# A change to a kernel

A Trainium2 kernel in raw Bass. Each change is traced through the code before it is run; then its result is given, and at the end why.

## The inputs

The reference program's inputs, by name, type and shape:

~~~text
x: float32 [8, 128, 512]
itok_B_2_6: int32 [8]
itok_Bx16_0_63: int32 [8, 16]
itok_B_207_1644: int32 [8]
condB_codebook: float32 [8]
itok_B_3_7: int32 [8]
L0_cond_W_gate: float32 [1376, 512]
L0_cond_W_up: float32 [1376, 512]
L0_cond_W_down: float32 [512, 1376]
L0_cond_A_gate: float32 [1, 16, 16, 512]
L0_cond_B_gate: float32 [1, 16, 1376, 16]
L0_cond_A_up: float32 [1, 16, 16, 512]
L0_cond_B_up: float32 [1, 16, 1376, 16]
L0_cond_A_down: float32 [1, 16, 16, 1376]
L0_cond_B_down: float32 [1, 16, 512, 16]
L1_cond_Wq: float32 [4096, 512]
L1_cond_Wk: float32 [1024, 512]
L1_cond_Wv: float32 [1024, 512]
L1_cond_Wo: float32 [512, 4096]
L1_cond_q_norm_w: float32 [128]
L1_cond_k_norm_w: float32 [128]
L1_cond_k_cache: float32 [64, 32, 8, 128]
L1_cond_v_cache: float32 [64, 32, 8, 128]
L2_cond_weight: float32 [512, 512]
L2_cond_scale_log: float32 [512, 4, 1]
L2_cond_lora_A: float32 [64, 512]
L2_cond_lora_B: float32 [512, 64]
L3_cond_weight: float32 [8, 512, 512]
~~~

## The kernel

This version passes the check below. Parts that the changes do not touch are left out, as marked.

~~~python
from contextlib import ExitStack
import numpy as np
import concourse.bass as bass
from concourse import mybir
F32 = mybir.dt.float32
F32R = mybir.dt.float32r
BF16 = mybir.dt.bfloat16
I32 = mybir.dt.int32
ALU = mybir.AluOpType
ACT = mybir.ActivationFunctionType
AX_X = mybir.AxisListType.X
P = 128
B, T, HID = 8, 128, 512
C = HID // P
F = 1376
FC = 11
FTAIL = F - (FC - 1) * P
RANK = 16
HALF = 4
HT = HALF * T
FP = FC * P
CH = FC + 1
D, HQ, HK = 128, 32, 8
REP = HQ // HK
NPP, PSIZE = 16, 32
L = NPP * PSIZE
LC = L // P
# ... lines 28 to 30 left out
QW = REP * D
QKV = QW + 2 * D
# ... lines 33 to 37 left out
SCALE = 1.0 / float(np.sqrt(D))
# ... lines 39 to 47 left out
class Unit:
    def __init__(self, turn, k):
        self.turn, self.k = turn, k
    def __add__(self, n):
        return Unit(self.turn, self.k + n)
    def exists(self):
        return self.turn is not None or 0 <= self.k < UNITS
    def back(self, n):
        return self.turn is not None or self.k >= n
    def new_head(self):
        return self.k % B == 0 and self.exists() and (self.turn is not None or self.k > 0)
    @property
    def seq(self):
        return self.k % B
    @property
    def head(self):
        return self.k // B if self.turn is None else self.turn + self.k // B
    def count(self, per, n):
        return self.k * per + n if self.turn is None else self.turn * (B * per) + (self.k * per + n)
    def heads(self, per, n):
        return (self.k // B) * per + n if self.turn is None else self.turn * per + ((self.k // B) * per + n)
def run_steps(engine, step):
    for k in range(DEPTH):
        step(Unit(None, k))
    with engine.Fori(0, HK - 1) as turn:
        for k in range(DEPTH, DEPTH + B):
            step(Unit(turn, k))
    for k in range(UNITS - B + DEPTH, UNITS + DEPTH - 1):
        step(Unit(None, k))
def staged(u, kind, c):
    n = c // 2 + 1 + (2 if kind == "out" else 0)
    return u.heads(4 * 16, 16 * n)
# ... lines 80 to 83 left out
def cond_resid_kernel(nc, ins, out):
    ctx = ExitStack()
    with ctx:
# ... lines 87 to 92 left out
        k_pages = dram("k_pages", (B, L, HK, D))
        v_pages = dram("v_pages", (B, L, HK, D))
        w2_dram = dram("w2_dram", (P, C, HID))
        sc0 = ctx.enter_context(nc.psum_tensor("sc0", [P, 2, 512], F32))
        sc1 = ctx.enter_context(nc.psum_tensor("sc1", [P, 2, 512], F32))
        ring0 = ctx.enter_context(nc.psum_tensor("ring0", [P, 512], F32))
        ring1 = ctx.enter_context(nc.psum_tensor("ring1", [P, 512], F32))
        o_ps = ctx.enter_context(nc.psum_tensor("o_ps", [P, 512], F32))
        proj_ps = ctx.enter_context(nc.psum_tensor("proj_ps", [P, 512], F32))
        score_ps = [sc0, sc1]
        ring = [ring0, ring1]
        gate_ps = [sc0[:, 0, :], sc0[:, 1, :]]
        up_ps = [sc1[:, 0, :], sc1[:, 1, :]]
        seq_ps = [o_ps[:, :], proj_ps[:, :], sc0[:, 0, :], sc1[:, 0, :]]
        down_ps = [o_ps[:, :], proj_ps[:, :]]
        x_sb = keep("x_sb", [P, B, HID])
        rope_tab = keep("rope_tab", [P, 4, B, D])
        mask = keep("mask", [P, B, KEYS], BF16)
        ident = keep("ident", [P, P])
        half_neg = keep("half_neg", [P, 8])
        idx = keep("idx", [1, B * NPP + 2 * B], I32)
# ... lines 114 to 127 stand in the diff
        blk = l0_sb("blk", [P, 2 * HT], BF16)
        tb_h = l0_sb("tb_h", [P, 3, HT], F32R)
        tb_l = l0_sb("tb_l", [P, 3, HT], F32R)
        e_sb = l0_sb("e_sb", [P, 2, HT])
        wd_raw = l0_sb("wd_raw", [P, 3, HID])
        lbd = l0_sb("lbd", [P, HID])
        wd_h = l0_sb("wd_h", [P, 2, HID], F32R)
        wd_l = l0_sb("wd_l", [P, 2, HID], F32R)
        prep = l0_sb("prep", [P, 9, HID])
        l2a = l0_sb("l2a", [LORA2, HID])
        l2b = l0_sb("l2b", [LORA2, HID])
        small = l0_sb("small", [P, 40])
        len_i = l0_sb("len_i", [P, B], I32)
        pos_i = l0_sb("pos_i", [P, B], I32)
        nw = l0_sb("nw", [P, 3, D])
        key_i = e_sb[:, 1, :].bitcast(I32)
        tb_raw = e_sb[:, 0, :]
        xT_raw = x_sb[:, HALF:, :]
        l0.close()
# ... lines 147 to 165 stand in the diff
        sq_k = l1_sb("sq_k", [P, D])
        q_cos = l1_sb("q_cos", [P, QW])
        q_sin = l1_sb("q_sin", [P, QW])
        k_cos = l1_sb("k_cos", [P, D])
        k_sin = l1_sb("k_sin", [P, D])
        qTh = l1_sb("qTh", [P, 2, QW], F32R)
        qTl = l1_sb("qTl", [P, 2, QW], F32R)
        kTh = l1_sb("kTh", [P, 2, KEYS], F32R)
        kTl = l1_sb("kTl", [P, 2, KEYS], F32R)
        p_sb = l1_sb("p_sb", [P, 6, KEYS])
        pTh = l1_sb("pTh", [P, KC, QW], F32R)
        pTl = l1_sb("pTl", [P, KC, QW], F32R)
        oTh = l1_sb("oTh", [P, QW], F32R)
        oTl = l1_sb("oTl", [P, QW], F32R)
        var = l1_sb("var", [P, 2, 8])
        rstd = l1_sb("rstd", [P, 2, 8])
        top = l1_sb("top", [P, 8])
        bias = l1_sb("bias", [P, 8])
        total = l1_sb("total", [P, 8])
        inv = l1_sb("inv", [P, 8])
# ... lines 186 to 189 left out
        w2 = l2_sb("w2", [P, C, HID])
        w3 = l2_sb("w3", [P, 2, C, HID])
# ... lines 192 to 195 left out
        ident_set iota_set blk_set const_set w2_put w2_in w2_ready delta delta_copied scale_exp w2_loaded
        t_done gate_up exp_g ln_g sigmoid gated lad_used down x1_added
        step_done ang_ready sin_ready rope_ready mask_ready x1T x1h x1l wqkv_h wqkv_l wo_h wo_l
        q_done kv_done q_copied k_copied q_sq k_sq q_ss k_ss q_var k_var q_pow k_pow
# ... lines 200 to 203 left out
        S = {n: sem(n) for n in names}
# ... lines 205 to 209 left out
        stage_in = [sem(f"stage_in_{n}") for n in range(2)]
# ... lines 211 to 214 left out
        def w_count(q):
            whole, n = divmod(q, CH)
            if q % 2 == 0:
                return (whole * (B + CH // 2 - 1) + B + n // 2) * 16
            return (whole * (CH // 2) + n // 2 + 1) * 16
        def wd_block(q):
            whole, n = divmod(q, CH)
            return whole * FC + n
        def wd_source(q):
            return lbd[:, :] if q % CH == FC else wd_raw[:, wd_block(q) % 3, :]
# ... lines 225 to 229 left out
        def _(sp):
            def load(dst, src, s):
                sp.dma_start(dst, src).then_inc(s, 16)
            load(idx[:, 0:B * NPP], ins["pages"].rearrange("(a b) n -> a (b n)", a=1), S["idx_in"])
            load(idx[:, B * NPP:B * NPP + B], ins["ad0"].rearrange("(a b) -> a b", a=1), S["idx_in"])
            load(idx[:, B * NPP + B:], ins["ad3"].rearrange("(a b) -> a b", a=1), S["idx_in"])
            load(xT_raw, ins["xT"][:, :, 0:HT], S["xT_in"])
            sp.wait_ge(S["idx_in"], 48)
            def adapter(b):
                return sp.value_load(idx[0:1, B * NPP + b:B * NPP + b + 1], min_val=0, max_val=15)
            def load_w(q):
                hf, n = divmod(q, CH)
                if q >= 2:
                    sp.wait_ge(S["w_lo"], q - 1)
# ... lines 244 to 249 left out
                if m == FC - 1:
                    sp.wait_ge(S["w_zero"], hf + 1)
# ... lines 252 to 255 left out
            def load_wd(q):
                hf, n = divmod(q, CH)
                r = wd_block(q)
                if r >= 3:
                    before = r - 3
                    sp.wait_ge(S["wd_lo"], before // FC * CH + before % FC + 1)
                if n == FC - 1:
                    sp.wait_ge(S["wd_zero"], hf + 1)
                load(wd_raw[0:rows(n), r % 3, :], ins["WdT"][n * P:n * P + rows(n), :], wd_in[r % 3])
            copied = [0]
            def copy_keys(many):
                for n in range(copied[0], min(copied[0] + many, B * NPP)):
                    b, j = divmod(n, NPP)
                    pg = sp.value_load(idx[0:1, n:n + 1], min_val=0, max_val=63)
                    load(k_pages[b, j * PSIZE:(j + 1) * PSIZE, :, :].rearrange("s h d -> s (h d)"),
                         ins["k_cache"][bass.ds(pg, 1), :, :, :].rearrange("a s h d -> (a s) (h d)"), k_page_in[b])
                copied[0] += many
# ... lines 273 to 276 left out
            sp.wait_ge(S["xl_set"], C)
            load(xT_raw, ins["xT"][:, :, HT:], S["xT_in"])
            load(x_sb[:, 0:HALF, :], ins["x"][0:HALF].rearrange("b t n -> t b n"), x_in[0])
            for b in range(B):
                load(lbd[b * RANK:(b + 1) * RANK, :],
                     ins["BdT"][bass.ds(adapter(b), 1), :, :].rearrange("a r f -> (a r) f"), S["lbd_in"])
            for q in range(4, CH):
                load_w(q)
                copy_keys(5)
            for n in range(3):
                load_wd(n)
            load_w(CH)
            load_w(CH + 1)
            for n in range(3, FC):
                load_wd(n)
                copy_keys(1)
            sp.wait_ge(S["xl_set"], 2 * C)
            load(x_sb[:, HALF:, :], ins["x"][HALF:].rearrange("b t n -> t b n"), x_in[1])
# ... lines 295 to 304 stand in the diff
            def load_k(u):
                if u.turn is None and u.k < B or u.turn is not None:
                    sp.wait_ge(k_page_in[u.seq], NPP * 16)
                if u.turn is not None or u.k >= 1:
                    sp.wait_ge(S["kcT"], u.count(1, 0))
                sp.dma_start(k_raw[:, :, :], of_head(k_pages, u)).then_inc(k_load, 16)
            def load_v(u):
                if u.turn is None and u.k < B or u.turn is not None:
                    sp.wait_ge(v_page_in[u.seq], NPP * 16)
                if u.turn is not None or u.k >= 1:
                    sp.wait_ge(S["vl_set"], u.count(1, 0))
                sp.dma_start(v_raw[:, :, :], of_head(v_pages, u)).then_inc(v_load, 16)
            def load_wqkv(u, c):
                sp.dma_start(stage[:, c % 2, :],
                             ins["Wqkv"][bass.ds(u.head, 1), :, c, :].rearrange("a p n -> (a p) n")
                             ).then_inc(stage_in[c % 2], 16)
            def load_wo(u, h):
                sp.dma_start(stage[:, h % 2, 0:HID],
# ... lines 323 to 340 stand in the diff
                        sp.wait_ge(S["wqkv_l"], u.heads(C, h + 3))
                    else:
                        sp.wait_ge(S["wo_l"], u.heads(REP, h - 1))
                    load_wo(u, h)
            def load_in(u, c):
                if u.new_head():
                    if c < 2:
                        sp.wait_ge(S["wo_l"], (u + -1).heads(REP, c + 3))
                    else:
                        sp.wait_ge(S["wqkv_l"], u.heads(C, c - 1))
                    load_wqkv(u, c)
            def step(u):
                load_out(u + -3, 3)
                load_out(u + -1, 0)
                if u.exists() and (u.turn is not None or u.k > 0):
                    load_k(u)
                load_in(u + 4, 0)
                load_out(u + -1, 1)
                if (u + -1).exists() and (u.turn is not None or u.k > 1):
                    load_v(u + -1)
# ... lines 361 to 364 left out
            run_steps(sp, step)
            sp.wait_ge(S["kv_done"], UNITS)
            load(w2[:, :, :], w2_dram, S["w2_loaded"])
            for b in range(B):
                if b >= 2:
                    sp.wait_ge(S["l3_done"], b - 1)
                a = sp.value_load(idx[0:1, B * NPP + B + b:B * NPP + B + b + 1], min_val=0, max_val=7)
                load(w3[:, b % 2, :, :], ins["W3T"][bass.ds(a, 1), :, :, :].rearrange("a p c n -> (a p) c n"), w3_load[b % 2])
            for b in range(B):
                sp.wait_ge(S["x4_added"], b + 1)
                load(out[b, :, :], x_sb[:, b, :], S["stored"])
            sp.wait_ge(S["stored"], 16 * B)
        @block.gpsimd
        def _(pool):
            pool.dma_start(len_i[:, :], ins["lens"].partition_broadcast(P)).then_inc(S["len_in"], 16)
            pool.dma_start(nw[:, 2, 0:D // 2], ins["inv_freq"].partition_broadcast(P)).then_inc(S["nw_in"], 16)
# ... lines 381 to 403 left out
            for b in range(B):
                n = B * NPP + b
# ... lines 406 to 412 left out
            def copy_values(first, last):
                for n in range(first, last):
                    b, j = divmod(n, NPP)
# ... lines 416 to 422 left out
            for g in range(C):
                if g:
                    pool.wait_ge(S["w2_put"], 16 * g)
                pool.dma_start(prep[:, 0, :], ins["W2T"][:, g, :]).then_inc(S["w2_in"], 16)
                pool.dma_start(prep[:, 1, :], ins["slT"][g, :].partition_broadcast(P)).then_inc(S["w2_in"], 16)
                copy_values(g * 2 * NPP, (g + 1) * 2 * NPP)
                pool.wait_ge(S["w2_ready"], g + 1)
                pool.dma_start(w2_dram[:, g, :], prep[:, 0, :]).then_inc(S["w2_put"], 16)
            def split_v(u):
# ... lines 432 to 434 left out
                pool.tensor_tensor(vl[:, u.k % 2, :, :], v_raw[:, :, :], vh[:, u.k % 2, :, :].bitcast(F32), ALU.subtract
                                   ).then_inc(S["vl_set"], 1)
            def turn_and_norm(u):
# ... lines 438 to 452 left out
                if u.back(1):
# ... lines 454 to 458 left out
                if u.back(2):
# ... lines 460 to 463 left out
                if u.back(2):
# ... lines 465 to 474 left out
        def _(act_e):
# ... lines 476 to 479 left out
            def group_scale(g):
# ... lines 481 to 483 left out
                act_e.activation(prep[:, 2, :], ring[1][:, :], ACT.Copy).then_inc(S["delta_copied"], 1)
                act_e.wait_ge(S["w2_in"], 32 * (g + 1))
                act_e.activation(prep[:, 1, :], prep[:, 1, :], ACT.Exp).then_inc(S["scale_exp"], 1)
            def split_x(hf):
                act_e.wait_ge(S["xT_in"], 16 * (hf + 1))
                if hf:
                    act_e.wait_ge(S["gate_up"], 2 * FC)
                for c in range(C):
                    act_e.activation(xT_h[:, c, :], xT_raw[:, c, :], ACT.Copy).then_inc(S["xh_set"], 1)
            def split_w(q):
                hf, n = divmod(q, CH)
                act_e.wait_ge(w_in[q % 2], w_count(q))
                if n == 0:
                    if hf:
                        act_e.wait_ge(S["gate_up"], 2 * (hf * FC - 1))
                    for k in range(2):
                        i = act_e.activation(w_h[:, q % 2, k, 0:C, :].rearrange("p c (b r) -> p b c r", b=B),
                                             lora_factors(q % 2)[:, k, :, :, :], ACT.Copy)
# ... lines 502 to 504 left out
                if m == 0:
                    if hf:
                        act_e.wait_ge(S["gate_up"], 2 * hf * FC)
                elif m == 1:
                    act_e.wait_ge(S["t_done"], 2 * hf + 2)
                else:
                    act_e.wait_ge(S["gate_up"], 2 * (hf * FC + m - 1))
                if q == 1:
                    act_e.wait_ge(S["lb_in"], B * 16)
                act_e.activation(w_h[:, q % 2, :, 0:C, :], w_blocks(q % 2), ACT.Copy)
                act_e.activation(w_h[:, q % 2, :, C, :], lb[:, :, m * P:(m + 1) * P], ACT.Copy).then_inc(S["w_hi"], 1)
            def high_t(hf, k):
                act_e.wait_ge(S["t_masked"], 3 * hf + k + 1)
                act_e.activation(tb_h[:, k, :], tb_raw, ACT.Copy).then_inc(S["t_hi"], 1)
            def high_act(n):
                act_e.wait_ge(S["act_f"], n + 1)
                if n == FC:
                    act_e.wait_ge(S["down"], HALF)
                act_e.activation(act_h[:, n % FC, :], e_sb[:, n % 2, :], ACT.Copy).then_inc(S["act_hi"], 1)
                if n == 0:
                    act_e.wait_ge(S["lad_in"], 2 * B * 16)
                if n >= 2:
                    act_e.wait_ge(S["lad_used"], n - 1)
                act_e.activation(lad_h[:, n % 2, :].rearrange("p (b r) -> p b r", b=B), lad[:, :, n % FC, :], ACT.Copy
                                 ).then_inc(S["lad_hi"], 1)
            def split_wd(q):
                if q % CH == FC:
                    act_e.wait_ge(S["lbd_in"], 16 * B)
                else:
                    act_e.wait_ge(wd_in[wd_block(q) % 3], 16 * (wd_block(q) // 3 + 1))
# ... lines 535 to 540 stand in the diff
                n = B * NPP + b
                a = act_e.value_load(idx[0:1, n:n + 1], min_val=0, max_val=15)
                act_e.dma_start(lb[b * RANK:(b + 1) * RANK, :, 0:F],
                                ins["BguT"][bass.ds(a, 1), :, :, :].rearrange("a r k f -> (a r) k f")).then_inc(S["lb_in"], 16)
                if b == 3:
                    split_x(0)
            split_w(0)
            split_w(1)
            high_t(0, 0)
            high_t(0, 1)
            sines()
            for hf in range(2):
                for m in range(FC):
                    n = hf * FC + m
                    if m < FC - 1:
                        split_w(hf * CH + m + 2)
                    act_e.wait_ge(S["gate_up"], 2 * n + 1)
                    if n >= 2:
# ... lines 559 to 561 left out
                    if n == 1:
                        act_e.wait_ge(S["key_copied"], 1)
                    e = e_sb[:, n % 2, :]
                    act_e.activation(e, gate_ps[n % 2], ACT.Exp, scale=-1.0).then_inc(S["exp_g"], 1)
                    if m:
                        high_act(n - 1)
                    act_e.wait_ge(S["exp_g"], n + 1)
                    act_e.activation(e, e, ACT.Ln, bias=1.0).then_inc(S["ln_g"], 1)
                    act_e.wait_ge(S["ln_g"], n + 1)
                    act_e.activation(e, e, ACT.Exp, scale=-1.0).then_inc(S["sigmoid"], 1)
                    if m == 3:
                        group_scale(2 * hf)
                high_act(hf * FC + FC - 1)
                split_wd(hf * CH)
                split_wd(hf * CH + 1)
                high_t(hf, 2)
                for k in range(2, CH):
# ... lines 579 to 584 stand in the diff
                    if hf == 0 and k == 7:
                        split_w(CH + 1)
                        high_t(1, 0)
                        high_t(1, 1)
            for b in range(B):
# ... lines 590 to 605 stand in the diff
            def new_wo(u, h):
                if u.new_head():
                    split_wo(u, h)
            def exp(u, h):
                if not u.exists():
                    return
                act_e.wait_ge(S["biased"], u.count(REP, h + 1))
                if h == 0 and u.back(1):
                    act_e.wait_ge(S["inverted"], u.count(REP, 0))
                act_e.activation(p_sb[:, p_slot(u, h), :], p_sb[:, p_slot(u, h), :], ACT.Exp, bias=bias[:, h:h + 1],
                                 scale=rstd[:, u.k % 2, h:h + 1], accum_out=total[:, h:h + 1]
                                 ).then_inc(S["exped"], 1)
            def normalise(u, h):
                if not u.exists():
                    return
                act_e.wait_ge(S["inverted"], u.count(REP, h + 1))
                act_e.activation(p_sb[:, p_slot(u, h), :], p_sb[:, p_slot(u, h), :], ACT.Copy,
                                 scale=inv[:, h:h + 1]).then_inc(S["normed_s"], 1)
            def high_pt(u, c):
# ... lines 625 to 627 left out
                if u.back(1):
                    act_e.wait_ge(S["pv"], u.count(KC, c + 1 - KC))
                act_e.activation(pTh[:, c, :], ring[c % 2][:, :], ACT.Copy).then_inc(S["pth"], 1)
            def high_v(u):
# ... lines 632 to 634 left out
                if u.back(2):
                    act_e.wait_ge(S["pv"], (u + -2).count(KC, KC))
                act_e.activation(vh[:, u.k % 2, :, :], v_raw[:, :, :], ACT.Copy).then_inc(S["vh_set"], 1)
            def high_o(u):
# ... lines 639 to 641 left out
                if u.back(1):
                    act_e.wait_ge(S["y"], u.count(1, 0))
                act_e.activation(oTh[:, :], o_ps[:, :], ACT.Copy).then_inc(S["oh"], 1)
            def copy_q(u):
# ... lines 646 to 648 left out
                if u.back(1):
                    act_e.wait_ge(S["qcos"], u.count(1, 0))
                    act_e.wait_ge(S["qsin"], u.count(2, 0))
                act_e.activation(q_sb[:, :], proj_ps[:, :], ACT.Copy).then_inc(S["q_copied"], 1)
            def square_q(u):
# ... lines 654 to 656 left out
                if u.back(1):
                    act_e.wait_ge(S["q_ss"], u.count(1, 0))
                act_e.activation(sq_q[:, :], q_sb[:, :], ACT.Square).then_inc(S["q_sq"], 1)
            def copy_k(u):
                if not u.exists():
                    return
                act_e.wait_ge(S["kv_done"], u.count(1, 1))
                if u.back(1):
                    act_e.wait_ge(S["kcos"], u.count(1, 0))
                    act_e.wait_ge(S["ksin"], u.count(2, 0))
                act_e.activation(k_sb[:, :], proj_ps[:, 0:D], ACT.Copy).then_inc(S["k_copied"], 1)
            def high_new_v(u):
                if not u.exists():
                    return
                act_e.wait_ge(S["kv_done"], u.count(1, 1))
                if u.back(4):
                    act_e.wait_ge(S["pv"], (u + -4).count(KC, KC))
                act_e.activation(vnh[:, u.k % 4, :], proj_ps[:, D:2 * D], ACT.Copy).then_inc(S["vnh_set"], 1)
            def square_k(u):
# ... lines 676 to 678 left out
                if u.back(1):
                    act_e.wait_ge(S["k_ss"], u.count(1, 0))
                act_e.activation(sq_k[:, :], k_sb[:, :], ACT.Square).then_inc(S["k_sq"], 1)
            def slot_free(u):
                if u.back(2):
                    act_e.wait_ge(S["score"], (u + -2).count(REP, REP))
            def high_cached_k(u):
                if not u.exists():
                    return
                slot_free(u)
                act_e.wait_ge(S["kcT"], u.count(1, 1))
                act_e.activation(kTh[:, u.k % 2, 0:L], ring[1][:, :], ACT.Copy).then_inc(S["kch"], 1)
            def high_q(u):
                if not u.exists():
                    return
                slot_free(u)
                act_e.wait_ge(S["qT"], u.count(1, 1))
                act_e.activation(qTh[:, u.k % 2, :], ring[0][:, :], ACT.Copy).then_inc(S["qh"], 1)
            def high_new_k(u):
                if not u.exists():
                    return
# ... lines 700 to 709 stand in the diff
                exp(u + -2, 1)
                high_q(u + -1)
                new_wqkv(u, 2)
                high_new_k(u + -1)
                exp(u + -2, 2)
                new_wqkv(u, 3)
                new_wo(u + -2, 0)
                exp(u + -2, 3)
                normalise(u + -2, 1)
                normalise(u + -2, 2)
                new_wo(u + -2, 1)
                copy_q(u)
                high_pt(u + -2, 0)
                high_pt(u + -2, 1)
                exp(u + -1, 0)
                copy_k(u)
                high_pt(u + -2, 2)
                high_new_v(u)
                new_wqkv(u + 1, 0)
                square_k(u)
                high_pt(u + -2, 3)
                new_wo(u + -2, 2)
                high_pt(u + -2, 4)
                square_q(u)
                new_wqkv(u + 1, 1)
                high_cached_k(u)
                new_wo(u + -2, 3)
            run_steps(act_e, step)
            for b in range(B):
                act_e.wait_ge(S["x2T_done"], b + 1)
                if b >= 2:
                    act_e.wait_ge(S["l2_done"], b - 1)
                act_e.activation(x2T[:, b % 2, :, :], ring[0][:, :].rearrange("p (c t) -> p c t", c=C),
                                 ACT.Copy).then_inc(S["x2T_copied"], 1)
                act_e.wait_ge(S["x3T_done"], b + 1)
                if b >= 2:
                    act_e.wait_ge(S["l3_done"], b - 1)
                act_e.activation(x3T[:, b % 2, :, :], ring[1][:, :].rearrange("p (c t) -> p c t", c=C),
                                 ACT.Copy).then_inc(S["x3T_copied"], 1)
        @block.tensor
        def _(pe):
            mm = nc.tensor.matmul
            pe.wait_ge(S["ident_set"], 2)
            def delta(g):
                if g:
                    pe.wait_ge(S["delta_copied"], g)
                else:
# ... lines 757 to 765 left out
            def lora_in(hf):
                q = hf * CH
# ... lines 768 to 778 left out
            def gate_up(n):
                hf, m = divmod(n, FC)
                q = hf * CH + m + 1
                pe.wait_ge(S["w_hi"], q + 1)
                pe.wait_ge(S["w_lo"], q + 1)
                for k, bank in enumerate((gate_ps, up_ps)):
# ... lines 785 to 792 left out
                    three(bank[n % 2], [((w_h[:, q % 2, k, C, :], w_l[:, q % 2, k, C, :]), (tb_h[:, k, :], tb_l[:, k, :]))],
                          False, True).then_inc(S["gate_up"], 1)
            def lora_down(n):
# ... lines 796 to 800 left out
                i = three(ring[0][:, :], [((lad_h[:, n % 2, :], lad_l[:, n % 2, :]), (act_h[:, m, :], act_l[:, m, :]))],
                          m == 0, m == FC - 1)
                i.then_inc(S["lad_used"], 1)
            def down(hf, k):
                q = hf * CH + k
# ... lines 806 to 813 left out
                for j in range(HALF):
                    ts = slice(j * T, (j + 1) * T)
                    a = (act_h[:, k, ts], act_l[:, k, ts]) if k < FC else (tb_h[:, 2, ts], tb_l[:, 2, ts])
                    i = three(seq_ps[j], [(a, (wd_h[:, q % 2, :], wd_l[:, q % 2, :]))], k == 0, k == FC)
                    if k == FC:
                        i.then_inc(S["down"], 1)
# ... lines 820 to 822 left out
            for hf in range(2):
                for m in range(FC):
                    n = hf * FC + m
                    gate_up(n)
# ... lines 827 to 833 left out
                for k in range(CH):
                    down(hf, k)
# ... lines 836 to 844 left out
            def project(u, cols, width, name):
# ... lines 846 to 850 left out
                for c in range(C):
                    if cols == 0 and b == 0:
                        pe.wait_ge(S["wqkv_h"], u.heads(C, c + 1))
                        pe.wait_ge(S["wqkv_l"], u.heads(C, c + 1))
                    for a, w in ((xh, wh), (xh, wl), (xl, wh)):
# ... lines 856 to 858 left out
            def project_q(u):
                if not u.exists():
                    return
                if u.back(3):
# ... lines 863 to 869 left out
            def project_kv(u):
# ... lines 871 to 873 left out
                project(u, QW, 2 * D, "kv_done")
            def scores(u, h):
                if not u.exists():
                    return
                hs = slice(h * D, (h + 1) * D)
# ... lines 879 to 882 left out
                if h >= 2 or u.back(1):
# ... lines 884 to 905 left out
            def attend(u, c):
# ... lines 907 to 909 left out
                if c == 0:
                    pe.wait_ge(S["vl_set"], u.count(1, 1))
                    pe.wait_ge(S["vnl_set"], u.count(1, 1))
                    if u.back(1):
                        pe.wait_ge(S["ol"], u.count(1, 0))
                if c < LC:
# ... lines 916 to 921 left out
            def output(u):
# ... lines 923 to 932 left out
                for h in range(REP):
                    if u.seq == 0:
                        pe.wait_ge(S["wo_h"], u.heads(REP, h + 1))
                        pe.wait_ge(S["wo_l"], u.heads(REP, h + 1))
                    hs = slice(h * D, (h + 1) * D)
                    for a, w in ((oTh, woh), (oTh, wol), (oTl, woh)):
# ... lines 939 to 941 left out
            def transpose_keys(u):
# ... lines 943 to 945 left out
                if u.back(2):
# ... lines 947 to 951 left out
                for c in range(LC):
                    i = nc.tensor.transpose(ring[1][:, c * P:(c + 1) * P], k_raw[:, c, :], ident[:, :])
                i.then_inc(S["kcT"], 1)
            def transpose_queries(u):
# ... lines 956 to 958 left out
                if u.back(2):
# ... lines 960 to 1025 left out
        def _(dve):
# ... lines 1027 to 1044 left out
            def reduce_angles(n):
# ... lines 1046 to 1049 left out
                then(v.tensor_scalar(turns, turns, ROUND, None, ALU.subtract))
# ... lines 1051 to 1055 left out
            def split_x(hf):
                for c in range(C):
                    dve.wait_ge(S["xh_set"], C * hf + c + 1)
                    v.tensor_tensor(xT_l[:, c, :], xT_raw[:, c, :], xT_h[:, c, :].bitcast(F32), ALU.subtract
                                    ).then_inc(S["xl_set"], 1)
            def split_w(q):
                hf, n = divmod(q, CH)
                dve.wait_ge(S["w_hi"], q + 1)
                if n == 0:
                    for k in range(2):
                        i = v.tensor_tensor(w_l[:, q % 2, k, 0:C, :].rearrange("p c (b r) -> p b c r", b=B),
                                            lora_factors(q % 2)[:, k, :, :, :],
                                            w_h[:, q % 2, k, 0:C, :].rearrange("p c (b r) -> p b c r", b=B).bitcast(F32),
                                            ALU.subtract)
# ... lines 1070 to 1072 left out
                v.tensor_tensor(w_l[:, q % 2, :, C, :], lb[:, :, m * P:(m + 1) * P], w_h[:, q % 2, :, C, :].bitcast(F32),
                                ALU.subtract)
                v.tensor_tensor(w_l[:, q % 2, :, 0:C, :], w_blocks(q % 2), w_h[:, q % 2, :, 0:C, :].bitcast(F32),
                                ALU.subtract).then_inc(S["w_lo"], 1)
# ... lines 1077 to 1079 left out
            def mask_t(hf, k):
# ... lines 1081 to 1087 left out
                v.tensor_tensor(tb_raw, ring[k % 2][:, :], blk[:, hf * HT:(hf + 1) * HT], ALU.mult
                                ).then_inc(S["t_masked"], 1)
                dve.wait_ge(S["t_hi"], 3 * hf + k + 1)
                v.tensor_tensor(tb_l[:, k, :], tb_raw, tb_h[:, k, :].bitcast(F32), ALU.subtract).then_inc(S["t_lo"], 1)
            def split_wd(q):
                dve.wait_ge(S["wd_hi"], q + 1)
                v.tensor_tensor(wd_l[:, q % 2, :], wd_source(q), wd_h[:, q % 2, :].bitcast(F32), ALU.subtract
                                ).then_inc(S["wd_lo"], 1)
                if q % CH == FC - 4:
# ... lines 1097 to 1136 left out
            def weight2(g, part):
# ... lines 1138 to 1150 left out
                        v.tensor_scalar(leaf[n], norm, t, code[:, 2 * n + 1:2 * n + 2], ALU.is_gt, ALU.mult)
                        then(v.tensor_scalar(tmp, norm, t, code[:, 2 * n:2 * n + 1], ALU.is_le, ALU.mult))
                        then(v.tensor_tensor(leaf[n], leaf[n], tmp, ALU.add))
                elif part == 3:
                    for t, low, high in ((1, 0, 1), (5, 2, 3), (3, 0, 2)):
                        then(v.tensor_scalar(tmp, norm, thr[:, t:t + 1], None, ALU.is_gt))
                        then(v.copy_predicated(leaf[low], tmp.bitcast(I32), leaf[high]))
                elif part == 4:
                    then(v.tensor_tensor(tmp, leaf[0], norm, ALU.subtract))
                    then(v.tensor_tensor(tmp, tmp, norm, ALU.add))
                    then(v.tensor_tensor(tmp, tmp, scale, ALU.mult))
                    v.tensor_tensor(w, tmp, delta, ALU.add).then_inc(S["w2_ready"], 1)
            def low_act(n):
                dve.wait_ge(S["act_hi"], n + 1)
                v.tensor_tensor(act_l[:, n % FC, :], e_sb[:, n % 2, :], act_h[:, n % FC, :].bitcast(F32), ALU.subtract
                                ).then_inc(S["act_lo"], 1)
                dve.wait_ge(S["lad_hi"], n + 1)
# ... lines 1168 to 1173 stand in the diff
                    if m < FC - 1:
                        split_w(hf * CH + m + 2)
                    if m:
                        low_act(n - 1)
                    e = e_sb[:, n % 2, :]
                    dve.wait_ge(S["sigmoid"], n + 1)
                    v.tensor_tensor(e, gate_ps[n % 2], e, ALU.mult).then_inc(S["gated"], 1)
                    dve.wait_ge(S["gated"], n + 1)
                    dve.wait_ge(S["gate_up"], 2 * n + 2)
                    v.tensor_tensor(e, up_ps[n % 2], e, ALU.mult).then_inc(S["act_f"], 1)
                    if n == 0:
                        masks()
                    elif n == 1:
                        rotary_tables()
                    elif n == 2:
                        codebook()
                    if 4 <= m < 9:
                        weight2(2 * hf, m - 4)
                low_act(hf * FC + FC - 1)
                split_wd(hf * CH)
                split_wd(hf * CH + 1)
# ... lines 1195 to 1200 stand in the diff
                        split_w(CH)
                        split_x(1)
                    if hf == 0 and k == 7:
                        split_w(CH + 1)
                        mask_t(1, 0)
                        mask_t(1, 1)
                dve.wait_ge(x_in[hf], 16)
                for j in range(HALF):
                    b = hf * HALF + j
                    dve.wait_ge(S["down"], b + 1)
                    v.tensor_tensor(x_sb[:, b, :], x_sb[:, b, :], seq_ps[j], ALU.add).then_inc(S["x1_added"], 1)
            for b in range(B):
# ... lines 1213 to 1226 stand in the diff
            def new_wo(u, h):
                if u.new_head():
                    split_wo(u, h)
            def mask_max(u, h):
                if not u.exists():
                    return
                dve.wait_ge(S["score"], u.count(REP, h + 1))
                ago = 2 if h < 2 else 1
                if u.back(ago):
                    dve.wait_ge(S["pt"], (u + -ago).count(KC, KC))
                dve.sem_inc(S["max_begun"], 1)
                v.tensor_tensor_reduce(out=p_sb[:, p_slot(u, h), :].rearrange("p (s k) -> p s k", s=2),
                                       in0=score_ps[h % 2][:, :, 0:SPLIT],
                                       in1=mask[:, u.seq, :].rearrange("p (s k) -> p s k", s=2),
                                       scale=1.0, scalar=LOWEST, op0=ALU.add, op1=ALU.max,
                                       accum_out=top[:, h:h + 1]).then_inc(S["topped"], 1)
                dve.wait_ge(S["topped"], u.count(REP, h + 1))
                if h == 0:
                    dve.wait_ge(S["q_pow"], u.count(1, 1))
                if u.back(1):
# ... lines 1247 to 1249 left out
            def invert(u, h):
# ... lines 1251 to 1253 left out
                if (h == 1 or h == 2) and u.back(1):
# ... lines 1255 to 1262 left out
            def low_pt(u, c):
# ... lines 1264 to 1266 left out
                v.tensor_tensor(pTl[:, c, :], ring[c % 2][:, :], pTh[:, c, :].bitcast(F32), ALU.subtract
                                ).then_inc(S["ptl"], 1)
            def low_o(u):
# ... lines 1270 to 1272 left out
                v.tensor_tensor(oTl[:, :], o_ps[:, :], oTh[:, :].bitcast(F32), ALU.subtract).then_inc(S["ol"], 1)
# ... lines 1274 to 1278 left out
            def cos_q(u):
# ... lines 1280 to 1282 left out
                if u.back(1):
                    dve.wait_ge(S["qT"], u.count(1, 0))
                v.tensor_tensor(q_cos[:, :].rearrange("p (h d) -> p h d", h=REP),
                                q_sb[:, :].rearrange("p (h d) -> p h d", h=REP),
                                rope_tab[:, 0, u.seq, :].unsqueeze(1).to_broadcast([P, REP, D]),
                                ALU.mult).then_inc(S["qcos"], 1)
            def mean_square_q(u):
# ... lines 1290 to 1293 left out
                if u.back(2):
# ... lines 1295 to 1298 left out
                v.tensor_scalar(var[:, par, 0:REP], var[:, par, 0:REP], 1.0 / D, EPS, ALU.mult, ALU.add
                                ).then_inc(S["q_var"], 1)
            def low_cached_k(u):
# ... lines 1302 to 1304 left out
                v.tensor_tensor(kTl[:, u.k % 2, 0:L], ring[1][:, :], kTh[:, u.k % 2, 0:L].bitcast(F32), ALU.subtract
                                ).then_inc(S["kcl"], 1)
            def cos_k(u):
# ... lines 1308 to 1310 left out
                if u.back(1):
                    dve.wait_ge(S["knT"], u.count(1, 0))
                v.tensor_tensor(k_cos[:, :], k_sb[:, :], rope_tab[:, 2, u.seq, :], ALU.mult).then_inc(S["kcos"], 1)
            def mean_square_k(u):
# ... lines 1315 to 1318 left out
                if u.back(2):
# ... lines 1320 to 1322 left out
                v.tensor_scalar(var[:, par, REP:REP + 1], var[:, par, REP:REP + 1], 1.0 / D, EPS, ALU.mult, ALU.add
                                ).then_inc(S["k_var"], 1)
            def low_new_v(u):
# ... lines 1326 to 1328 left out
                v.tensor_tensor(vnl[:, u.k % 4, :], proj_ps[:, D:2 * D], vnh[:, u.k % 4, :].bitcast(F32), ALU.subtract
# ... lines 1330 to 1335 left out
                v.tensor_tensor(k_cos[:, :], k_cos[:, :], k_sin[:, :], ALU.add).then_inc(S["ksum"], 1)
            def scale_k(u):
                if not u.exists():
                    return
                dve.wait_ge(S["ksum"], u.count(1, 1))
                dve.wait_ge(S["k_pow"], u.count(1, 1))
                v.tensor_scalar(k_cos[:, :], k_cos[:, :], rstd[:, u.k % 2, REP:REP + 1], None, ALU.mult
                                ).then_inc(S["krope"], 1)
            def low_q(u):
                if not u.exists():
                    return
                dve.wait_ge(S["qh"], u.count(1, 1))
                v.tensor_tensor(qTl[:, u.k % 2, :], ring[0][:, :], qTh[:, u.k % 2, :].bitcast(F32), ALU.subtract
                                ).then_inc(S["ql"], 1)
            def low_new_k(u):
                if not u.exists():
                    return
# ... lines 1353 to 1362 stand in the diff
                normalise(u + -2, 0)
                invert(u + -2, 3)
                new_wo(u + -2, 0)
                normalise(u + -2, 3)
                mask_max(u + -1, 0)
                new_wo(u + -2, 1)
                mask_max(u + -1, 1)
                low_pt(u + -2, 0)
                low_pt(u + -2, 1)
                cos_q(u)
                cos_k(u)
                low_pt(u + -2, 2)
                invert(u + -1, 0)
                low_new_v(u)
                new_wqkv(u + 1, 0)
                low_pt(u + -2, 3)
                mean_square_k(u)
# ... lines 1380 to 1409 left out
def kernel(**inputs):
# ... lines 1411 to 1423 left out
    wq = g["L1_cond_Wq"].T.reshape(HID, HK, QW)
    wk = g["L1_cond_Wk"].T.reshape(HID, HK, D)
    wv = g["L1_cond_Wv"].T.reshape(HID, HK, D)
    arrays = {
        "x": g["x"],
        "xT": blocks(g["x"].reshape(B * T, HID).T),
# ... lines 1430 to 1434 left out
        "inv_freq": _np.float32(1.0) / _np.power(10000.0, _np.arange(0, D, 2) / D).astype(_np.float32),
# ... lines 1436 to 1444 left out
        "WoT": g["L1_cond_Wo"].T.reshape(HK, REP, D, HID).transpose(0, 2, 1, 3),
# ... lines 1446 to 1459 left out
    out = nc.dram_tensor("out", (B, T, HID), F32, kind="ExternalOutput").ap()
# ... lines 1461 to 1463 left out
~~~

## The check

Each version is built for the chip and then run in the instruction-level simulator with its race detector on. The run must end, and the outputs must be finite and agree with the reference within bounds. A version can fail by a data race, a semaphore race, a deadlock, NaN or inf, wrong values, a read of memory that it has not written, or a refusal by the build. The simulator fills memory that was never written with NaN and refuses most reads of bytes that still belong to an earlier tile. The race detector takes semaphore waits and drains, with what follows from them, as order. Queue order serves between TensorE's matmuls and transposes, except in the row-tile case below; on another engine it does not order a compute instruction's write after an earlier compute instruction's read, whatever the distance. It also counts as data races, when nothing orders them, two engines on one PSUM bank and 32-partition quadrant, reads included; two matmuls from different row tiles of one tiling mode into one bank and quadrant; and two Pool instructions in which different Q7 cores both read or both write the same 16 partitions, the cores being counted from each operand's start partition. A wait on an engine's compute instruction covers its earlier compute instructions. Most reads of SBUF or PSUM bytes last written under another tensor's name are refused, padding included.

## Change 1, to the kernel above

~~~diff
--- before.py
+++ after.py
@@ -114,14 +114,14 @@
         l0 = ExitStack()
         def l0_sb(name, shape, dt=F32):
             return l0.enter_context(nc.sbuf_tensor(name, shape, dt))
-        act_h = l0_sb("act_h", [P, FC, HT], F32R)
-        act_l = l0_sb("act_l", [P, FC, HT], F32R)
         xT_h = l0_sb("xT_h", [P, C, HT], F32R)
         xT_l = l0_sb("xT_l", [P, C, HT], F32R)
         w_raw = l0_sb("w_raw", [P, 2, 2 * C * P])
         w_h = l0_sb("w_h", [P, 2, 2, C + 1, P], F32R)
         w_l = l0_sb("w_l", [P, 2, 2, C + 1, P], F32R)
         lb = l0_sb("lb", [P, 2, FP])
+        act_h = l0_sb("act_h", [P, FC, HT], F32R)
+        act_l = l0_sb("act_l", [P, FC, HT], F32R)
         lad = l0_sb("lad", [P, B, FC, RANK])
         lad_h = l0_sb("lad_h", [P, 2, P], F32R)
         lad_l = l0_sb("lad_l", [P, 2, P], F32R)
@@ -147,19 +147,19 @@
         l1 = ExitStack()
         def l1_sb(name, shape, dt=F32):
             return l1.enter_context(nc.sbuf_tensor(name, shape, dt))
+        stage = l1_sb("stage", [P, 2, QKV])
+        wh = l1_sb("wh", [P, C, QKV], F32R)
+        wl = l1_sb("wl", [P, C, QKV], F32R)
+        woh = l1_sb("woh", [P, REP, HID], F32R)
+        wol = l1_sb("wol", [P, REP, HID], F32R)
+        k_raw = l1_sb("k_raw", [P, LC, D])
+        v_raw = l1_sb("v_raw", [P, LC, D])
         xh = l1_sb("xh", [P, B, C, T], F32R)
         xl = l1_sb("xl", [P, B, C, T], F32R)
-        wh = l1_sb("wh", [P, C, QKV], F32R)
-        wl = l1_sb("wl", [P, C, QKV], F32R)
-        stage = l1_sb("stage", [P, 2, QKV])
-        k_raw = l1_sb("k_raw", [P, LC, D])
-        v_raw = l1_sb("v_raw", [P, LC, D])
         vh = l1_sb("vh", [P, 2, LC, D], F32R)
         vl = l1_sb("vl", [P, 2, LC, D], F32R)
         vnh = l1_sb("vnh", [P, 4, D], F32R)
         vnl = l1_sb("vnl", [P, 4, D], F32R)
-        woh = l1_sb("woh", [P, REP, HID], F32R)
-        wol = l1_sb("wol", [P, REP, HID], F32R)
         q_sb = l1_sb("q_sb", [P, QW])
         k_sb = l1_sb("k_sb", [P, D])
         sq_q = l1_sb("sq_q", [P, QW])
@@ -295,10 +295,6 @@
             for q in range(CH + 2, 2 * CH):
                 load_w(q)
                 copy_keys(5)
-            for n in range(FC):
-                load_wd(CH + n)
-                copy_keys(1)
-            copy_keys(B * NPP)
             def of_head(pages, u):
                 v = pages[u.seq, :, :, :].rearrange("(c p) h d -> p c (h d)", p=P)
                 return v[:, :, bass.ds(u.head * D, D)]
@@ -323,18 +319,28 @@
                              ins["WoT"][bass.ds(u.head, 1), :, h, :].rearrange("a p n -> (a p) n")
                              ).then_inc(stage_in[h % 2], 16)
             first = Unit(None, 0)
-            sp.wait_ge(S["down"], B)
-            sp.wait_ge(S["w2_put"], 16 * C)
-            for c in range(2):
-                load_wqkv(first, c)
-            load_k(first)
-            for c in range(2, C):
-                sp.wait_ge(S["wqkv_l"], c - 1)
-                load_wqkv(first, c)
-            load_v(first)
-            for h in range(REP):
-                sp.wait_ge(S["wqkv_l" if h < 2 else "wo_l"], h + 3 if h < 2 else h - 1)
-                load_wo(first, h)
+            for n in range(FC):
+                load_wd(CH + n)
+                copy_keys(1)
+                if n == 2:
+                    sp.wait_ge(S["gate_up"], 4 * FC)
+                    load_wqkv(first, 0)
+                    load_wqkv(first, 1)
+                    load_k(first)
+                if n == 4:
+                    for c in (2, 3):
+                        sp.wait_ge(S["wqkv_l"], c - 1)
+                        load_wqkv(first, c)
+                    load_v(first)
+                if n == 6:
+                    for h in (0, 1):
+                        sp.wait_ge(S["wqkv_l"], h + 3)
+                        load_wo(first, h)
+                if n == 8:
+                    for h in (2, 3):
+                        sp.wait_ge(S["wo_l"], h - 1)
+                        load_wo(first, h)
+            copy_keys(B * NPP)
             def load_out(u, h):
                 if u.new_head():
                     if h < 2:
@@ -535,6 +541,16 @@
                 if q >= 2:
                     act_e.wait_ge(S["wd_used"], q - 1)
                 act_e.activation(wd_h[:, q % 2, :], wd_source(q), ACT.Copy).then_inc(S["wd_hi"], 1)
+            def split_wqkv(u, c):
+                if c == 0 and u.back(1):
+                    act_e.wait_ge(S["kv_done"], u.count(1, 0))
+                act_e.wait_ge(stage_in[c % 2], staged(u, "in", c))
+                act_e.activation(wh[:, c, :], stage[:, c % 2, :], ACT.Copy).then_inc(S["wqkv_h"], 1)
+            def split_wo(u, h):
+                if h == 0 and u.back(1):
+                    act_e.wait_ge(S["y"], u.count(1, 0))
+                act_e.wait_ge(stage_in[h % 2], staged(u, "out", h))
+                act_e.activation(woh[:, h, :], stage[:, h % 2, 0:HID], ACT.Copy).then_inc(S["wo_h"], 1)
             act_e.wait_ge(S["idx_in"], 48)
             act_e.wait_ge(S["zero_set"], 1)
             for b in range(B):
@@ -579,6 +595,11 @@
                     split_wd(hf * CH + k)
                     if k == 2:
                         group_scale(2 * hf + 1)
+                    if hf and 3 <= k < 11:
+                        if k < 7:
+                            split_wqkv(Unit(None, 0), k - 3)
+                        else:
+                            split_wo(Unit(None, 0), k - 7)
                     if hf == 0 and k == 3:
                         split_w(CH)
                         split_x(1)
@@ -590,16 +611,6 @@
                 act_e.wait_ge(S["x1T"], b + 1)
                 act_e.activation(xh[:, b, :, :], ring[b % 2][:, :].rearrange("p (c t) -> p c t", c=C),
                                  ACT.Copy).then_inc(S["x1h"], 1)
-            def split_wqkv(u, c):
-                if c == 0 and u.back(1):
-                    act_e.wait_ge(S["kv_done"], u.count(1, 0))
-                act_e.wait_ge(stage_in[c % 2], staged(u, "in", c))
-                act_e.activation(wh[:, c, :], stage[:, c % 2, :], ACT.Copy).then_inc(S["wqkv_h"], 1)
-            def split_wo(u, h):
-                if h == 0 and u.back(1):
-                    act_e.wait_ge(S["y"], u.count(1, 0))
-                act_e.wait_ge(stage_in[h % 2], staged(u, "out", h))
-                act_e.activation(woh[:, h, :], stage[:, h % 2, 0:HID], ACT.Copy).then_inc(S["wo_h"], 1)
             def new_wqkv(u, c):
                 if u.new_head():
                     split_wqkv(u, c)
@@ -700,10 +711,6 @@
                 slot_free(u)
                 act_e.wait_ge(S["knT"], u.count(1, 1))
                 act_e.activation(kTh[:, u.k % 2, L:KEYS], ring[1][:, 0:T], ACT.Copy).then_inc(S["knh"], 1)
-            for c in range(C):
-                split_wqkv(Unit(None, 0), c)
-            for h in range(REP):
-                split_wo(Unit(None, 0), h)
             def step(u):
                 high_v(u + -2)
                 high_o(u + -3)
@@ -1168,6 +1175,14 @@
                 v.tensor_tensor(lad_l[:, n % 2, :].rearrange("p (b r) -> p b r", b=B), lad[:, :, n % FC, :],
                                 lad_h[:, n % 2, :].rearrange("p (b r) -> p b r", b=B).bitcast(F32), ALU.subtract
                                 ).then_inc(S["lad_lo"], 1)
+            def split_wqkv(u, c):
+                dve.wait_ge(S["wqkv_h"], u.heads(C, c + 1))
+                v.tensor_tensor(wl[:, c, :], stage[:, c % 2, :], wh[:, c, :].bitcast(F32), ALU.subtract
+                                ).then_inc(S["wqkv_l"], 1)
+            def split_wo(u, h):
+                dve.wait_ge(S["wo_h"], u.heads(REP, h + 1))
+                v.tensor_tensor(wol[:, h, :], stage[:, h % 2, 0:HID], woh[:, h, :].bitcast(F32), ALU.subtract
+                                ).then_inc(S["wo_l"], 1)
             for hf in range(2):
                 for m in range(FC):
                     n = hf * FC + m
@@ -1195,6 +1210,11 @@
                 mask_t(hf, 2)
                 for k in range(2, CH):
                     split_wd(hf * CH + k)
+                    if hf and 3 <= k < 11:
+                        if k < 7:
+                            split_wqkv(Unit(None, 0), k - 3)
+                        else:
+                            split_wo(Unit(None, 0), k - 7)
                     if k % 2 == 0 and k < 11:
                         weight2(2 * hf + 1, k // 2 - 1)
                     if hf == 0 and k == 3:
@@ -1213,14 +1233,6 @@
                 dve.wait_ge(S["x1h"], b + 1)
                 v.tensor_tensor(xl[:, b, :, :], ring[b % 2][:, :].rearrange("p (c t) -> p c t", c=C),
                                 xh[:, b, :, :].bitcast(F32), ALU.subtract).then_inc(S["x1l"], 1)
-            def split_wqkv(u, c):
-                dve.wait_ge(S["wqkv_h"], u.heads(C, c + 1))
-                v.tensor_tensor(wl[:, c, :], stage[:, c % 2, :], wh[:, c, :].bitcast(F32), ALU.subtract
-                                ).then_inc(S["wqkv_l"], 1)
-            def split_wo(u, h):
-                dve.wait_ge(S["wo_h"], u.heads(REP, h + 1))
-                v.tensor_tensor(wol[:, h, :], stage[:, h % 2, 0:HID], woh[:, h, :].bitcast(F32), ALU.subtract
-                                ).then_inc(S["wo_l"], 1)
             def new_wqkv(u, c):
                 if u.new_head():
                     split_wqkv(u, c)
@@ -1353,10 +1365,6 @@
                 dve.wait_ge(S["knh"], u.count(1, 1))
                 v.tensor_tensor(kTl[:, u.k % 2, L:KEYS], ring[1][:, 0:T], kTh[:, u.k % 2, L:KEYS].bitcast(F32), ALU.subtract
                                 ).then_inc(S["knl"], 1)
-            for c in range(C):
-                split_wqkv(Unit(None, 0), c)
-            for h in range(REP):
-                split_wo(Unit(None, 0), h)
             def step(u):
                 mean_square_q(u + -1)
                 invert(u + -2, 2)
~~~

### Trace

1. The diff, in order.
- l0: `act_h`, `act_l` move behind `lb`.
- l1: `stage`, `wh`, `wl`, `woh`, `wol`, `k_raw`, `v_raw` move to the front, and `xh`, `xl` follow them.
- SP: the `load_wd(CH + n)` loop moves down, with first-head loads inside it at n = 2, 4, 6, 8. `sp.wait_ge(S["down"], B)` and `sp.wait_ge(S["w2_put"], 16 * C)` go, and `gate_up >= 4 * FC` comes.
- ACT and DVE: `split_wqkv`, `split_wo` are defined earlier and called for unit 0 inside the hf = 1 down loop at k = 3..10. The calls before `step` go.

2. Byte map from the common base, since `l0.close()` precedes l1. For l0: `xT_h` 0–8192, `xT_l` –16384, `w_raw` –24576, `w_h` –34816, `w_l` –45056, `lb` –56320, `act_h` –78848, `act_l` –101376, `lad` –107008, `lad_h`/`lad_l` –109056, `blk` –111104, `tb_h`/`tb_l` –123392, `e_sb` –127488, `wd_raw` –133632, `lbd` –135680, `wd_h`/`wd_l` –143872, `prep` –162304.
For l1: `stage` 0–6144, `wh` –18432, `wl` –30720, `woh` –38912, `wol` –47104, `k_raw` –49152, `v_raw` –51200, `xh` –67584, `xl` –83968. From there both versions place the rest alike in total, as the diff only permutes; no growth.

3. Do the early loads hit live l0 bytes? All seven moved l1 tensors end at 51200, inside `xT_h`..`lb`. The new wait is `gate_up >= 44`. Each n increments twice and n runs 0..21, so 44 is the last gate/up matmul. PE matmuls complete in program order, so the earlier readers of `xT_*`, `w_h`, `w_l` are finished as well. DVE and ACT readers of `w_raw` and `lb` precede, because `gate_up` waits `w_hi` and `w_lo` at `q + 1`. ACT writes `wh` only after `stage_in`, DVE writes `wl` only after `wqkv_h`; both inherit that order. `act_h`, `act_l`, still read by `down`, start at 56320, above 51200. The moved layout holds for these loads.

4. Can `xh` (51200–67584) overwrite `act_h` early? ACT waits `x1T` in its loop after both halves. PE issues that transpose after the printed `down(hf, k)` calls, and it completes after them. No early overwrite there.

5. Can the interleaving lock up? SP at n = 2: `load_wd(CH + 2)` has r = 13, before = 10, wait `wd_lo >= 11`, met in half 0. Then `gate_up >= 44`: all `load_w` were issued above, so it is reachable. n = 3: r = 14, before = 11, `wd_lo >= 13`, which is DVE's `split_wd(12)`. n = 4: `wd_lo >= 14`, then `wqkv_l >= 1`, made at k = 3 (its wd block was issued at n = 3), and `wqkv_l >= 2`, made at k = 4 (block issued at the head of n = 4). n = 6: `wqkv_l >= 3, 4` from k = 5, 6, blocks issued. n = 8: `wo_l >= 1, 2` from k = 7, 8, blocks issued. n = 10: `wd_zero >= 2`; DVE's branch at `q % CH == FC - 4` is k = 7, already behind, though the increment itself is left out. ACT at k = 9, 10 needs the loads issued at n = 8. No cycle in the printed lines.

6. Stage counts: `staged` gives c = 0, 1: 16; c = 2, 3: 32; h = 0, 1: 48; h = 2, 3: 64. Slot 0 is refilled after `wqkv_l >= 1`, which follows both the ACT and DVE reads; `load_wo(0)` waits `wqkv_l >= 3`. One load per semaphore is in flight, and each reuse is ordered.

7. `load_k(first)` needs `k_page_in[0] >= 256`: `copy_keys(5)` over q = 4..11 alone has copied 40 pages, more than 16. `load_v(first)` needs the Pool's g = 0 copies, issued before its `w2_ready` wait. Both are reachable.

8. What did the removed `w2_put` wait guard? Pool issues `pool.dma_start(w2_dram[:, g, :], prep[:, 0, :]).then_inc(S["w2_put"], 16)` for g = 0..3. The loop waits `16 * g` at its head, so 16, 32, 48 for g = 1, 2, 3. The completion of g = 3, value 64, is waited for only by the removed `sp.wait_ge(S["w2_put"], 16 * C)`. Is there a substitute in the printed code? ACT and DVE touch `w2_in` and `w2_ready`, which precede the g = 3 store. Later Pool increments such as `vl_set` show that Pool issued the DMA; the Trainium skill's DMA page says only the full completion count shows that the data moved, and two DMAs on one engine are not ordered either.

9. First consumer: SP's `load(w2[:, :, :], w2_dram, S["w2_loaded"])` follows only `sp.wait_ge(S["kv_done"], UNITS)`. `kv_done` is a PE count, with no path from the g = 3 store's completion. It reads `w2_dram[:, 3, :]` while nothing orders the write. Formerly SP's own earlier wait for 64 ordered it.

10. Second consumer: the store's source, `prep[:, 0, :]`, is 143872–145920. Continuing l1: `vh` from 83968, `vl` ends 92160, `vnh`/`vnl` 96256, `q_sb` 98304, `k_sb` 98816, `sq_q` 100864, `sq_k` 101376, `q_cos`..`k_sin` 106496, `qTh`/`qTl` 114688. With L = 512 plus T = 128 keys (the `KEYS` line is left out, but `L:KEYS` takes T columns), `kTh`/`kTl` end 124928, `p_sb` 140288, `pTh` 150528. `pTh[:, 1, :]` starts at 142336 and `pTh[:, 2, :]` at 144384, so both cover source bytes. `high_pt` of unit 0 writes them after ring transposes and, printed, no `w2_put`. Formerly the order went through SP's wait to `stage_in` and on to ACT. That order is gone.

11. Does the removed `down` wait leave another hole? Writers of the remaining l1 bytes come after `x1T`, hence after PE's downs; `wd_raw` and `lbd` are read by ACT and DVE ahead of those downs. Nothing further opens up. Left-out Pool lines (438–474) could hold another `w2_put` wait; none is printed.

12. Weighing: layout, staging counts and waits for the early loads stand up. The lost completion wait on the fourth `w2_put` leaves two unordered pairs: `pTh` over the DMA's source, met in unit 0, and later the `w2_dram` read. With waits as the only order across these engines, both hold on every schedule. The forecast is a report of a data race, with values probably right in practice since the store ends long before.

Verdict before the run: it fails with a data race (chance of passing: 10 in 100).

### Result

The version failed with a data race.

~~~text
RaceCondition: Single-core race (core 0)
WRITE(pTh) without proper synchronization with prior op READ(prep) that updates w2_put to 64, but this WRITE only waited on w2_put >= 48. The prior op is SDMA packets on SWDGE queue 0 (qPoolDynamic) engines 0,1,2,3,4,5,6,7,8,9,10,11,12,13,14,15 (#162 on engine 0).
Prior Instruction I-4637 :  PL DMACopy wait:S[w2_ready]>=4 out=[dt.float32@w2_dram_set+1536:[[2048, 128], [1, 512]]] in=[dt.float32@prep_set:[[4608, 128], [1, 512]]] queue=qPoolDynamic mode=Copy oob_is_err=True cce_op=AluOpType.bypass single_packet=False ant_dge_precooked=False  update:S[w2_put]+=16
Current Instruction I-5661 : ACT Activation wait:S[pt]>=2 out=[dt.float32r@pTh_set+512:[[2560, 128], [1, 512]]] in=[dt.float32@ring1_set:[[512, 128], [1, 512]], 0, 1, 0] func=ActivationFunctionType.Copy  update:S[pth]++1
~~~

## Trying a fix

Step 10 found this fault: `pTh+512` is `pTh[:, 1, :]`, `prep` is the fourth store's source, and the write inherited only 48 of 64. One SP wait before unit 1's load supplies it to ACT through `kcT`, and also covers step 9's `w2_dram` read.

~~~diff
--- before.py
+++ after.py
@@ -342,4 +342,5 @@
                         load_wo(first, h)
             copy_keys(B * NPP)
+            sp.wait_ge(S["w2_put"], 16 * C)
             def load_out(u, h):
                 if u.new_head():
~~~

SP's load_k of unit 1 now follows 64; ACT's `high_cached_k(1)` waits for that unit's `kcT` before unit 0's `high_pt`. The PE wait on `k_load` is left out but likely. The fourth `w2_ready` needs DVE's k = 10, whose loads SP has issued by then, so no cycle appears. The early first-head loads stay. A fault first seen later in attention remains the main risk; the direct cure outweighs it. Chance of passing: 85 in 100.

The patched version passed the check.

The run confirms that the one SP wait removes the reported race and that no cycle follows in the simulator; the patched version was not run on a chip. It cures the fault: the fourth store's completion now precedes unit 1's loads, which lose their overlap with that store, while the first head's loads stay early. Directly before `run_steps(sp, step)` would serve too. The `k_load` link on PE rests on left-out lines, and was marked likely.

## Why change 1 failed

The deciding rule is the one step 8 takes from the Trainium skill's DMA page: only the full increment shows that a DMA is finished. Before the change, SP's wait for the full count stood ahead of `load_wqkv(first, c)`, and `stage_in` carried it to ACT. A chip has the same missing order and could store overwritten bytes; whether its timing ever gets there is not run.

The trace in hindsight. Steps 8 and 10 decided it, and the reported pair is step 10's. The result settles step 11's doubt about a hidden `w2_put` wait for this pair.

Step 9's second fault, the `w2_dram` read after `kv_done`, was not reported. The patched version orders it as well, since SP itself waits for the fourth store long before it issues that load.

Step 5 on `wd_zero`, step 7 on Pool's value copies and step 4 on the `x1T` transposes leaned on left-out lines; the patched version bears them out in the simulator. Step 12's remark that the store ends long before is a guess.

To carry over. When loads are hoisted and a block of waits goes with them, list for each removed semaphore wait every DMA or other instruction whose completion only it covered. Then find by byte address every later write to the bytes it reads and every later read or write of the bytes it writes, in PSUM also every later access, reads included, by another engine to its bank and 32-partition quadrant, and check that some remaining wait or drain, or TensorE's queue order where it serves, orders each of them.
